# A change to a kernel

A Trainium2 kernel in raw Bass. Each change is traced through the code before it is run; then its result is given, and at the end why.

## The inputs

The reference program's inputs, by name, type and shape:

~~~text
x: float32 [4, 512, 128]
ctx_1024: float32 [4, 32, 128]
mask_1_bf0: bool [1]
L0_attn_Wq: float32 [128, 1024]
L0_attn_Wk: float32 [128, 1024]
L0_attn_Wv: float32 [128, 1024]
L0_attn_Wg: float32 [128, 1024]
L0_attn_Wa: float32 [128, 16]
L0_attn_ba: float32 [16]
L0_attn_Wo: float32 [1024, 128]
L0_attn_gn_w: float32 [1024]
L0_attn_gn_b: float32 [1024]
L0_xattn_W1: float32 [128, 128]
L0_xattn_b1: float32 [128]
L0_xattn_W2: float32 [128, 128]
L0_xattn_b2: float32 [128]
L0_xattn_W3: float32 [128, 128]
L0_ffn_Wqkv: float32 [6, 128, 3072]
L0_ffn_q_scale: float32 [6, 64]
L0_ffn_k_scale: float32 [6, 64]
L0_ffn_Wo: float32 [6, 1024, 128]
L0_ffn_ln_g: float32 [6, 128]
L0_ffn_ln_b: float32 [6, 128]
L0_ffn_W1: float32 [6, 128, 682]
L0_ffn_b1: float32 [6, 682]
L0_ffn_W2: float32 [6, 341, 128]
L0_ffn_b2: float32 [6, 128]
~~~

## The kernel

This version passes the check below. Parts that the changes do not touch are left out, as marked.

~~~python
import numpy as np
import concourse.bass as bass
from concourse import mybir
F32 = mybir.dt.float32
ALU = mybir.AluOpType
ACT = mybir.ActivationFunctionType
AX = mybir.AxisListType.X
PARTS = 128
def due(value):
    return not isinstance(value, int) or value > 0
def carver(arena):
    at = [0]
    def carve(*shape):
        n = int(np.prod(shape))
        a = at[0]
        at[0] += n
        v = arena[:, a:a + n]
        if len(shape) == 2:
            v = v.rearrange('p (a b) -> p a b', b=shape[1])
        if len(shape) == 3:
            v = v.rearrange('p (a b c) -> p a b c', b=shape[1], c=shape[2])
        return v
    return carve
def decoder(nc, io, LAYERS=6):
    BATCHES = 4
    SEQ = 512
    BLOCKS = 4
    FFN_PASSES = LAYERS * BATCHES
    ALL_BLOCKS = FFN_PASSES * BLOCKS
    def sb(name, shape):
        return nc.alloc_sbuf_tensor(name, shape, F32)
# ... lines 32 to 40 left out
    rotary_base = sb('base', [PARTS, 4, 4, 64])
    qk_scales = sb('scl', [PARTS, 4, LAYERS, 64])
    ident = sb('ident', [PARTS, PARTS])
    mean_w = sb('mean_w', [PARTS, PARTS])
    centre_w = sb('centre_w', [PARTS, PARTS])
    window_mask = sb('mask', [PARTS, 2, 64])
    tiny = sb('tiny', [PARTS, 2])
    arena = sb('work', [PARTS, 32000])
    cv = carver(arena)
    squares = cv(2, 1024)
    cos_part = cv(2, 1024)
    sin_part = cv(2, 1024)
    qk_norm = cv(2, 1024)
    sq_sums = sb('SS', [PARTS, 2, 16])
# ... lines 55 to 80 left out
    av = carver(arena)
    q_act = av(8, SEQ)
    k_act = av(8, SEQ)
    gate_act = av(8, SEQ)
    attn_heads = av(8, SEQ)
    v_chunk = av(1024)
    seg_operand = av(16, 128)
    pair_decay = av(16, 128)
    pair_scores = av(16, 128)
    head_decay = av(8, 128)
    q_decayed = av(8, 128)
    k_decayed = av(1024)
    state = av(8, 64)
# ... lines 94 to 96 left out
    log_alpha = av(256)
    tail_decay = av(16, 16)
    triangles = av(2, 128)
# ... lines 100 to 105 left out
    w_alpha = av(16)
    b_alpha = av(16)
    ones = av(128)
    x_residual = sb('X0', [PARTS, BATCHES * SEQ])
    ctx_t = av(128)
    w_cross = av(3, 128)
    b_cross = av(2)
# ... lines 113 to 123 left out
    ident_bf16 = nc.alloc_sbuf_tensor('ident_bf16', [PARTS, 128], BF16)
    window_bf16 = nc.alloc_sbuf_tensor('wmb', [PARTS, 2, 64], BF16)
    causal_bf16_mask = nc.alloc_sbuf_tensor('mkb', [PARTS, 128], BF16)
    psum = nc.alloc_psum_tensor('ps', [PARTS, 8, 512], F32)
# ... lines 128 to 132 left out
    x_loaded = nc.alloc_semaphore('x_loaded')
    wq_loaded = nc.alloc_semaphore('wq_loaded')
    wk_loaded = nc.alloc_semaphore('wk_loaded')
    wv_loaded = nc.alloc_semaphore('wv_loaded')
    wo_loaded = nc.alloc_semaphore('wo_loaded')
    w1_loaded = nc.alloc_semaphore('w1_loaded')
    w2_loaded = nc.alloc_semaphore('w2_loaded')
    constants_loaded = nc.alloc_semaphore('constants_loaded')
    zeroed = nc.alloc_semaphore('zeroed')
    block_shifted = nc.alloc_semaphore('block_shifted')
    q_projected = nc.alloc_semaphore('q_projected')
    k_projected = nc.alloc_semaphore('k_projected')
    q_squared = nc.alloc_semaphore('q_squared')
    k_squared = nc.alloc_semaphore('k_squared')
    k_sums = nc.alloc_semaphore('k_sums')
    sums_clamped = nc.alloc_semaphore('sums_clamped')
    norms_log = nc.alloc_semaphore('norms_log')
    inverse_norms = nc.alloc_semaphore('inverse_norms')
    tables_scaled = nc.alloc_semaphore('tables_scaled')
    q_cos = nc.alloc_semaphore('q_cos')
    q_sin = nc.alloc_semaphore('q_sin')
    k_cos = nc.alloc_semaphore('k_cos')
    k_sin = nc.alloc_semaphore('k_sin')
    q_rotated = nc.alloc_semaphore('q_rotated')
    k_rotated = nc.alloc_semaphore('k_rotated')
    q_normed = nc.alloc_semaphore('q_normed')
    k_normed = nc.alloc_semaphore('k_normed')
    q_turned = nc.alloc_semaphore('q_turned')
    k_turned = nc.alloc_semaphore('k_turned')
    q_turned_copied = nc.alloc_semaphore('q_turned_copied')
    k_turned_copied = nc.alloc_semaphore('k_turned_copied')
    scores_ready = nc.alloc_semaphore('scores_ready')
    scores_max = nc.alloc_semaphore('scores_max')
    scores_shifted = nc.alloc_semaphore('scores_shifted')
    probs_exp = nc.alloc_semaphore('probs_exp')
    probs_sum = nc.alloc_semaphore('probs_sum')
    probs_inverse = nc.alloc_semaphore('probs_inverse')
    probs_ready = nc.alloc_semaphore('probs_ready')
    probs_turned = nc.alloc_semaphore('probs_turned')
    probs_turned_copied = nc.alloc_semaphore('probs_turned_copied')
    heads_turned = nc.alloc_semaphore('heads_turned')
    heads_weighed = nc.alloc_semaphore('heads_weighed')
    heads_copied = nc.alloc_semaphore('heads_copied')
    x_updated = nc.alloc_semaphore('x_updated')
    attn_small_loaded = nc.alloc_semaphore('attn_small_loaded')
    causal_bf16 = nc.alloc_semaphore('causal_bf16')
    attn_projected = nc.alloc_semaphore('attn_projected')
    attn_activated = nc.alloc_semaphore('attn_activated')
    alpha_projected = nc.alloc_semaphore('alpha_projected')
    alpha_abs = nc.alloc_semaphore('alpha_abs')
    alpha_exp = nc.alloc_semaphore('alpha_exp')
    alpha_log = nc.alloc_semaphore('alpha_log')
    alpha_positive = nc.alloc_semaphore('alpha_positive')
    log_alpha_ready = nc.alloc_semaphore('log_alpha_ready')
    tail_sums = nc.alloc_semaphore('tail_sums')
    tail_decays = nc.alloc_semaphore('tail_decays')
    chunk_values = nc.alloc_semaphore('chunk_values')
    chunk_values_copied = nc.alloc_semaphore('chunk_values_copied')
    segment_operand = nc.alloc_semaphore('segment_operand')
    segment_sums = nc.alloc_semaphore('segment_sums')
    segment_decays = nc.alloc_semaphore('segment_decays')
    chunk_keys = nc.alloc_semaphore('chunk_keys')
    chunk_keys_decayed = nc.alloc_semaphore('chunk_keys_decayed')
    head_sums = nc.alloc_semaphore('head_sums')
    head_decays = nc.alloc_semaphore('head_decays')
    queries_decayed = nc.alloc_semaphore('queries_decayed')
    chunk_scores = nc.alloc_semaphore('chunk_scores')
    chunk_scores_decayed = nc.alloc_semaphore('chunk_scores_decayed')
    chunk_out = nc.alloc_semaphore('chunk_out')
    chunk_out_copied = nc.alloc_semaphore('chunk_out_copied')
    state_update = nc.alloc_semaphore('state_update')
    state_ready = nc.alloc_semaphore('state_ready')
    state_decayed = nc.alloc_semaphore('state_decayed')
    norm_stats = nc.alloc_semaphore('norm_stats')
    norm_aggregated = nc.alloc_semaphore('norm_aggregated')
    group_means = nc.alloc_semaphore('group_means')
    mean_offsets = nc.alloc_semaphore('mean_offsets')
    mean_offsets_squared = nc.alloc_semaphore('mean_offsets_squared')
    group_spread = nc.alloc_semaphore('group_spread')
    group_variances = nc.alloc_semaphore('group_variances')
    group_log = nc.alloc_semaphore('group_log')
    group_inverse = nc.alloc_semaphore('group_inverse')
    group_scale = nc.alloc_semaphore('group_scale')
    group_shift = nc.alloc_semaphore('group_shift')
    group_bias = nc.alloc_semaphore('group_bias')
    heads_normed = nc.alloc_semaphore('heads_normed')
    heads_gated = nc.alloc_semaphore('heads_gated')
    attn_out = nc.alloc_semaphore('attn_out')
    ln_input = nc.alloc_semaphore('ln_input')
    ln_mean = nc.alloc_semaphore('ln_mean')
    ln_centred = nc.alloc_semaphore('ln_centred')
    ln_squared = nc.alloc_semaphore('ln_squared')
    ln_variance = nc.alloc_semaphore('ln_variance')
    ln_log = nc.alloc_semaphore('ln_log')
    ln_inverse = nc.alloc_semaphore('ln_inverse')
    ln_done = nc.alloc_semaphore('ln_done')
    ctx_keys = nc.alloc_semaphore('ctx_keys')
    ctx_keys_copied = nc.alloc_semaphore('ctx_keys_copied')
    ctx_folded = nc.alloc_semaphore('ctx_folded')
    ctx_copied = nc.alloc_semaphore('ctx_copied')
    ctx_bias = nc.alloc_semaphore('ctx_bias')
    ctx_values = nc.alloc_semaphore('ctx_values')
    cross_logits = nc.alloc_semaphore('cross_logits')
    cross_max = nc.alloc_semaphore('cross_max')
    cross_shifted = nc.alloc_semaphore('cross_shifted')
    cross_exp = nc.alloc_semaphore('cross_exp')
    cross_sum = nc.alloc_semaphore('cross_sum')
    cross_inverse = nc.alloc_semaphore('cross_inverse')
    cross_probs = nc.alloc_semaphore('cross_probs')
    cross_turned = nc.alloc_semaphore('cross_turned')
    cross_turned_copied = nc.alloc_semaphore('cross_turned_copied')
    cross_out = nc.alloc_semaphore('cross_out')
    heads_turned_copied = nc.alloc_semaphore('heads_turned_copied')
    attn_projected_out = nc.alloc_semaphore('attn_projected_out')
    x_plus_attn = nc.alloc_semaphore('x_plus_attn')
    ffn_shifted = nc.alloc_semaphore('ffn_shifted')
    ffn_centred = nc.alloc_semaphore('ffn_centred')
    ffn_squared = nc.alloc_semaphore('ffn_squared')
    ffn_variance = nc.alloc_semaphore('ffn_variance')
    ffn_log = nc.alloc_semaphore('ffn_log')
    ffn_inverse = nc.alloc_semaphore('ffn_inverse')
    ffn_normed = nc.alloc_semaphore('ffn_normed')
    ffn_input = nc.alloc_semaphore('ffn_input')
    hidden_ready = nc.alloc_semaphore('hidden_ready')
    gate_gelu = nc.alloc_semaphore('gate_gelu')
    hidden_gated = nc.alloc_semaphore('hidden_gated')
    ffn_out = nc.alloc_semaphore('ffn_out')
    out_stored = nc.alloc_semaphore('out_stored')
    attn_wq_loaded = nc.alloc_semaphore('attn_wq_loaded')
    attn_wk_loaded = nc.alloc_semaphore('attn_wk_loaded')
    attn_wg_loaded = nc.alloc_semaphore('attn_wg_loaded')
    attn_wv_loaded = nc.alloc_semaphore('attn_wv_loaded')
    attn_wo_loaded = nc.alloc_semaphore('attn_wo_loaded')
    norm_consts_loaded = nc.alloc_semaphore('norm_consts_loaded')
    alpha_biased = nc.alloc_semaphore('alpha_biased')
    inter_done = nc.alloc_semaphore('inter_done')
    x_plus_out = nc.alloc_semaphore('x_plus_out')
    values_ready = nc.alloc_semaphore('values_ready')
    values_copied = nc.alloc_semaphore('values_copied')
    windows_loaded = nc.alloc_semaphore('windows_loaded')
    mask_ready = nc.alloc_semaphore('mask_ready')
    HIDDEN_CHUNKS = [128, 128, 85]
    def upto_all(count):
        return min(count, ALL_BLOCKS) if isinstance(count, int) else count
    def stages(g):
        n = g % 4
        f = g // 4 - (1 if n > 1 else 2)
        return (n, f if 0 <= f < FFN_PASSES else None, g < ALL_BLOCKS, 1 <= g <= ALL_BLOCKS, 2 <= g <= ALL_BLOCKS + 1, 3 <= g <= ALL_BLOCKS + 2)
    with nc.Block() as block:
        @block.sync
        def _(sp):
            sp.dma_start(x_all[:, :], io['x']).then_inc(x_loaded, 16)
            for t, k in ((triangles, 'tri'), (w_alpha, 'a_wa'), (b_alpha, 'a_ba'), (ones, 'ones'), (ctx_t, 'ctx'), (w_cross, 'x_w'), (b_cross, 'x_b')):
                sp.dma_start(t, io[k].rearrange('o h -> (o h)').partition_broadcast(PARTS) if k == 'a_ba' else io[k]).then_inc(attn_small_loaded, 16)
            sp.dma_start(w_q[:, :], io['a_wq']).then_inc(attn_wq_loaded, 16)
            sp.dma_start(w_k[:, :], io['a_wk']).then_inc(attn_wk_loaded, 16)
            sp.dma_start(w_gate[:, :], io['a_wg']).then_inc(attn_wg_loaded, 16)
            for t, k in ((ident[:], 'ident'), (head_mean_w, 'bd'), (norm_affine, 'a_gn')):
                sp.dma_start(t, io[k]).then_inc(norm_consts_loaded, 16)
# ... lines 292 to 303 left out
            def ffn_w(l):
                sp.dma_start(w_o[:, :, :], io['wo'][l].rearrange('(c p) n -> p c n', p=PARTS)).then_inc(wo_loaded, 16)
            def w1(l):
                sp.dma_start(w_1[:, :], io['w1'][l]).then_inc(w1_loaded, 16)
            def w2(l):
                sp.dma_start(w_2[:, 0:2, :], io['w2'][l, 0:256, :].rearrange('(c p) n -> p c n', p=PARTS)).then_inc(w2_loaded, 16)
                sp.dma_start(w_2[0:85, 2, :], io['w2'][l, 256:341, :]).then_inc(w2_loaded, 16)
# ... lines 311 to 313 left out
            def windows(m, j):
                own = v_rows[:, j % 2, :]
                before = v_rows[:, (j + 1) % 2, :]
                sp.wait_ge(values_copied, m + 1)
                for q in range(2):
                    at = 64 * q
                    cols = slice(512 * q, 512 * q + 512)
                    for w in range(1, 4):
                        sp.dma_start(v_win[at:at + 64, j % 2, w, :], own[32 * w - 32:32 * w + 32, cols]).then_inc(windows_loaded, 16)
                    sp.dma_start(v_win[at + 32:at + 64, j % 2, 0, :], own[0:32, cols]).then_inc(windows_loaded, 16)
                    sp.dma_start(v_win[at:at + 32, j % 2, 0, :], zero_rows[0:32, :] if j % 4 == 0 else before[96:128, cols]).then_inc(windows_loaded, 16)
# ... lines 325 to 352 left out
            for b in range(BATCHES):
                sp.wait_ge(ln_done, lf + b + 1)
                sp.dma_start(io['out'][:, b * SEQ:(b + 1) * SEQ], x_all[:, b * SEQ:(b + 1) * SEQ]).then_inc(out_stored, 16)
            sp.wait_ge(out_stored, 16 * BATCHES)
        @block.tensor
        def _(pe):
            mm = nc.tensor.matmul
            def ln(k):
                pe.wait_ge(ln_input, k - 3)
                mm(psum[:, 0, :], mean_w[:, :], normed[:, :], start=True, stop=True).then_inc(ln_mean, 1)
                pe.wait_ge(ln_squared, k + 1)
                mm(psum[:, 1, :], mean_w[:, :], spread[:, :], start=True, stop=True).then_inc(ln_variance, 1)
            def attn_setup():
                pe.wait_ge(x_loaded, 16)
                pe.wait_ge(attn_small_loaded, 16 * 7)
                for k in range(16):
                    m = mm(psum[:, 4, k * 16:k * 16 + 16], x_all[:, k * 128:k * 128 + 128], w_alpha, start=True, stop=True)
                m.then_inc(alpha_projected, 1)
                mm(psum[:, 0, 0:128], w_cross[:, 0, :], ctx_t, start=True, stop=True).then_inc(ctx_keys, 1)
                mm(psum[:, 3, 0:128], ctx_t, w_cross[:, 2, :], start=True, stop=True).then_inc(ctx_values, 1)
                pe.wait_ge(ctx_keys_copied, 1)
                mm(psum[:, 1, 0:128], w_cross[:, 1, :], ctx_k, start=True, stop=True).then_inc(ctx_folded, 1)
                mm(psum[0:1, 2, 0:128], b_cross[:, 0:1], ctx_k, start=True, stop=True).then_inc(ctx_bias, 1)
            def attn_project(b, t):
                w = (w_q, w_k, w_gate)[t // 8]
                i = 24 * b + t
                if t >= 4:
                    pe.wait_ge(attn_activated, i - 3)
                elif b:
                    pe.wait_ge(chunk_scores_decayed, 8 * b - (t < 2))
                mm(psum[:, t % 4, :], w[:, t % 8 * 128:t % 8 * 128 + 128], x_all[:, b * SEQ:b * SEQ + SEQ], start=True, stop=True).then_inc(attn_projected, 1)
            def group_mean(b):
                pe.wait_ge(norm_aggregated, b + 1)
                mm(psum[:, 5, 0:8], head_mean_w, chan_mean_var[:, :, 0], start=True, stop=True).then_inc(group_means, 1)
            def group_variance(b):
                pe.wait_ge(group_spread, b + 1)
                mm(psum[:, 5, 8:16], head_mean_w, group_vars[:, 0, :], start=True, stop=True).then_inc(group_variances, 1)
            def attn_output(b, c):
                if c == 0:
                    pe.wait_ge(chunk_out_copied, 4 * b + 4)
                pe.wait_ge(heads_gated, 8 * b + c + 1)
                m = mm(psum[:, 7, :], w_o[:, c, :], attn_heads[:, c, :], start=c == 0, stop=c == 7)
                if c == 7:
                    m.then_inc(attn_out, 1)
            def segments(k, half):
                n = k % 4
                if n == 0:
                    pe.wait_ge(attn_activated, 6 * k + 22 + 2 * half)
                else:
                    pe.wait_ge(chunk_scores_decayed, 2 * k - 1 + half)
                for j in (2 * half, 2 * half + 1):
                    mm(psum[:, j, :], ident_bf16[:, :], causal_bf16_mask[:, :].unsqueeze(1).broadcast_to([PARTS, 4, 128]), start=True, stop=False)
                    m = mm(psum[:, j, :], triangles[:, 1, :], seg_operand[:, 4 * j:4 * j + 4, :], start=False, stop=True)
                m.then_inc(segment_sums, 1)
            def pair_products(k, half):
                n = k % 4
                nn = slice(n * 128, n * 128 + 128)
                pe.wait_ge(segment_decays, 2 * k + 1 + half)
                for c in range(4):
                    for q in range(2):
                        m = mm(psum[:, 2 * half + q, c * 128:c * 128 + 128], k_act[64 * q:64 * q + 64, 4 * half + c, nn], q_act[64 * q:64 * q + 64, 4 * half + c, nn], start=True, stop=True)
                m.then_inc(chunk_scores, 1)
            def chunk(b, n):
                k = 4 * b + n
                xc = x_all[:, k * 128:k * 128 + 128]
                nn = slice(n * 128, n * 128 + 128)
                pe.wait_ge(segment_operand, k + 1)
                segments(k, 0)
                if due(3 * b + min(n, 3)):
# ... lines 422 to 430 left out
                if due(k):
                    pe.wait_ge(chunk_out_copied, k)
                if n < 3:
                    for c in range(8):
# ... lines 435 to 465 left out
                            m = mm(psum[64 * q:64 * q + 64, 4, c * 64:c * 64 + 64], k_decayed[:, c * 128 + q * 64:c * 128 + q * 64 + 64], v_chunk[:, c * 128 + q * 64:c * 128 + q * 64 + 64], start=True, stop=True)
                    m.then_inc(state_update, 1)
            def attention():
                attn_setup()
                pe.wait_ge(log_alpha_ready, 1)
                mm(psum[:, 5, 0:256], triangles[:, 1, :], log_alpha, start=True, stop=True).then_inc(tail_sums, 1)
                pe.wait_ge(ctx_copied, 3)
                for b in range(BATCHES):
                    for t in range(16):
                        if b == 0 and t == 0:
                            pe.wait_ge(attn_wq_loaded, 16)
                        if b == 0 and t == 8:
                            pe.wait_ge(attn_wk_loaded, 16)
                        if b and t == 8:
                            group_mean(b - 1)
                        if b and t == 12:
                            group_variance(b - 1)
                        attn_project(b, t)
                    if b == 0:
                        pe.wait_ge(attn_wg_loaded, 16)
                        pe.wait_ge(norm_consts_loaded, 16 * 3)
                        pe.wait_ge(attn_wv_loaded, 16)
                        pe.wait_ge(attn_wo_loaded, 16)
                    for c in range(8):
                        if b:
                            attn_output(b - 1, c)
                        attn_project(b, 16 + c)
                    if b == 0:
                        pe.wait_ge(causal_bf16, 2)
                        pe.wait_ge(tail_decays, 1)
                    for n in range(4):
                        chunk(b, n)
            def norm_mean(i, bank, at):
                if i < 4:
                    pe.wait_ge(x_plus_out, i + 1)
                else:
                    pe.wait_ge(ln_input, i - 3)
                mm(psum[:, bank, :], mean_w[:, :], at, start=True, stop=True).then_inc(ln_mean, 1)
            def norm_variance(i, bank):
                pe.wait_ge(ln_squared, i + 1)
                mm(psum[:, bank, :], mean_w[:, :], ln_spread_buf[:, i % 4, :], start=True, stop=True).then_inc(ln_variance, 1)
            def cross():
                last = BATCHES - 1
# ... lines 509 to 537 left out
            def step(g, n, f, a, b, c, d):
                par0 = (n - 1) % 2
                nb = (n - 1) % 4
                early = isinstance(g, int) and g < 3
                def project(R, w, half, at):
                    return mm(R[:, half, :], x_shift[:, 32 + at * 128:160 + at * 128], w[:, half * 512:half * 512 + 512], start=True, stop=True)
                def turn(R, src):
                    for t in range(8):
                        m = nc.tensor.transpose(flat(R)[:, t * 128:t * 128 + 128], src[:, t * 128:t * 128 + 128], ident[:, :])
                    return m
                def hid(k):
                    M = HIDDEN_CHUNKS[k]
                    mm(bank_f[0:M, 0, :], w_1[:, 341 + k * 128:341 + k * 128 + M], ffn_in[:, :], start=True, stop=True)
                    mm(bank_f[0:M, 1, :], w_1[:, k * 128:k * 128 + M], ffn_in[:, :], start=True, stop=True).then_inc(hidden_ready, 1)
# ... lines 552 to 678 left out
        def _(act):
            A = nc.scalar.activation
            LNEXP = 'natural_log_exp_and_others'
            nc.scalar.preload_act_table_set(LNEXP)
            def ln(k):
                act.wait_ge(ln_centred, k + 1)
                A(spread[:, :], centred[:, :], ACT.Square).then_inc(ln_squared, 1)
                act.wait_ge(ln_variance, k + 1)
                A(spread[:, :], psum[:, 1, :], ACT.Ln, bias=tiny[:, 0:1]).then_inc(ln_log, 1)
                act.wait_ge(ln_log, k + 1)
                A(spread[:, :], spread[:, :], ACT.Exp, scale=-0.5).then_inc(ln_inverse, 1)
            def attn_activate(b, t):
                act.wait_ge(attn_projected, 24 * b + t + 1)
                if b and t >= 16:
                    act.wait_ge(heads_gated, 8 * (b - 1) + t - 15)
                if b and t == 0:
                    act.wait_ge(chunk_scores, 8 * b)
                if b and t == 8:
                    act.wait_ge(chunk_keys, 3 * b)
                A((q_act, k_act, gate_act)[t // 8][:, t % 8, :], psum[:, t % 4, :], ACT.Silu if t < 16 else ACT.Sigmoid).then_inc(attn_activated, 1)
            def group_inverse_std(b):
                act.wait_ge(group_variances, b + 1)
                A(group_vars[:, 1, :], psum[:, 5, 8:16], ACT.Ln, bias=tiny[:, 0:1]).then_inc(group_log, 1)
                act.wait_ge(group_log, b + 1)
                A(group_vars[:, 1, :], group_vars[:, 1, :], ACT.Exp, scale=-0.5).then_inc(group_inverse, 1)
            def pair_decays(k, half):
                act.wait_ge(segment_sums, 2 * k + 1 + half)
                if k:
                    act.wait_ge(chunk_scores_decayed, 2 * k - 1 + half)
                A(pair_decay[:, 8 * half:8 * half + 8, :], psum[:, 2 * half:2 * half + 2, :].rearrange('p a (b c) -> p (a b) c', c=128), ACT.Exp).then_inc(segment_decays, 1)
# ... lines 709 to 731 left out
            def attention():
                act.wait_ge(alpha_biased, 1)
                A(alpha_soft, alpha_sum, ACT.Abs).then_inc(alpha_abs, 1)
                act.wait_ge(alpha_abs, 1)
                A(alpha_soft, alpha_soft, ACT.Exp, scale=-1.0).then_inc(alpha_exp, 1)
                act.wait_ge(alpha_exp, 1)
                A(alpha_soft, alpha_soft, ACT.Ln, bias=1.0).then_inc(alpha_log, 1)
                act.wait_ge(tail_sums, 1)
                A(tail_decay.rearrange('p a b -> p (a b)'), psum[:, 5, 0:256], ACT.Exp).then_inc(tail_decays, 1)
                for b in range(BATCHES):
                    for t in range(8):
                        attn_activate(b, t)
                    if b:
                        nc.scalar.preload_act_table_set(LNEXP)
                        group_inverse_std(b - 1)
                    for t in range(8, 24):
                        attn_activate(b, t)
                    nc.scalar.preload_act_table_set(LNEXP)
                    for n in range(4):
                        chunk(b, n)
            def norm_square(i):
                act.wait_ge(ln_centred, i + 1)
                A(ln_spread_buf[:, i % 4, :], ln_centred_buf[:, i % 4, :], ACT.Square).then_inc(ln_squared, 1)
            def norm_inverse(i, bank):
                act.wait_ge(ln_variance, i + 1)
                A(ln_spread_buf[:, i % 4, :], psum[:, bank, :], ACT.Ln, bias=tiny[:, 0:1]).then_inc(ln_log, 1)
                act.wait_ge(ln_log, i + 1)
                A(ln_spread_buf[:, i % 4, :], ln_spread_buf[:, i % 4, :], ACT.Exp, scale=-0.5).then_inc(ln_inverse, 1)
# ... lines 760 to 778 left out
            def step(g, n, f, a, b, c, d):
                def gelu(k):
                    M = HIDDEN_CHUNKS[k]
                    act.wait_ge(hidden_ready, 3 * f + k + 1)
                    if k == 0:
                        if due(f):
                            act.wait_ge(hidden_gated, 3 * f)
                    A(gate[0:M, k, :], bank_f[0:M, 0, :], ACT.Gelu, bias=layer_vecs[0:M, bass.ds(f // 4 * 9 + 3 + k, 1)]).then_inc(gate_gelu, 1)
                def exponentials():
                    act.wait_ge(scores_shifted, g - 1)
                    if due(g - 2):
                        act.wait_ge(probs_turned, g - 2)
                    A(probs[:, :, :, :], scores_sb[:, :, :, :], ACT.Exp).then_inc(probs_exp, 1)
# ... lines 792 to 881 left out
        def _(dve):
            V = nc.vector
            h16 = lambda ap: ap.rearrange('p (h d) -> p h d', d=64)
            def step(g, n, f, a, b, c, d):
                def hh(k):
                    M = HIDDEN_CHUNKS[k]
                    dve.wait_ge(gate_gelu, 3 * f + k + 1)
                    if k == 0:
                        if due(f):
                            dve.wait_ge(ffn_out, f)
                    V.scalar_tensor_tensor(out=hidden[0:M, k, :], in0=bank_f[0:M, 1, :], scalar=layer_vecs[0:M, bass.ds(f // 4 * 9 + k, 1)], in1=gate[0:M, k, :], op0=ALU.add, op1=ALU.mult).then_inc(hidden_gated, 1)
                def rotary(j, src, cos_done, sin_done, sin_free):
                    V.tensor_tensor(h16(cos_part[:, j, :]), h16(flat(src)), rotary_tabs[:, bass.ds(g // 16 * 1024 + (8 * j + n) * 64, 64)].unsqueeze(1).broadcast_to([PARTS, 16, 64]), ALU.mult).then_inc(cos_done, 1)
                    if due(g):
                        dve.wait_ge(sin_free, g)
                    halves = lambda ap: ap.rearrange('p (h s d) -> p h s d', s=2, d=32)
                    V.tensor_tensor(halves(sin_part[:, j, :]), halves(flat(src))[:, :, ::-1, :], rotary_tabs[:, bass.ds(g // 16 * 1024 + (8 * j + 4 + n) * 64, 64)].rearrange('p (s d) -> p s d', d=32).unsqueeze(1).broadcast_to([PARTS, 16, 2, 32]), ALU.mult).then_inc(sin_done, 1)
# ... lines 899 to 924 left out
                if a:
# ... lines 926 to 929 left out
                    if due(g):
                        dve.wait_ge(norms_log, g)
                    V.tensor_scalar(sq_clamped[:, :], sq_sums[:, :, :].rearrange('p a b -> p (a b)'), 1e-24, None, ALU.max).then_inc(sums_clamped, 1)
                if f is not None and n == 3:
                    dve.wait_ge(ffn_inverse, f + 1)
                    if due(f):
                        dve.wait_ge(ffn_input, f)
                    V.tensor_tensor(normed[:, :], bank_f[:, 1, :], spread[:, :], ALU.mult).then_inc(ffn_normed, 1)
                if f is not None and n == 0:
                    hh(2)
                if b:
# ... lines 941 to 944 left out
                    if due(g - 1):
                        dve.wait_ge(probs_exp, g - 1)
                    V.tensor_tensor(scores_sb[:, :, :, :], by_head(bank_y), row_max[:, :].rearrange('p (c q) -> p c q', q=2).unsqueeze(3).broadcast_to([PARTS, 8, 2, 64]), ALU.subtract).then_inc(scores_shifted, 1)
                if d:
                    dve.wait_ge(attn_projected_out, g - 2)
                    xc = x_all[:, bass.ds((g - 3) % 16 * 128, 128)]
                    V.tensor_tensor(xc, bank_f[:, 0, 0:128], xc, ALU.add).then_inc(x_plus_attn, 1)
            def ln(k, dst, dst2=None):
                dve.wait_ge(ln_mean, k + 1)
                V.tensor_tensor(centred[:, :], normed[:, :], psum[:, 0, :], ALU.subtract).then_inc(ln_centred, 1)
                dve.wait_ge(ln_inverse, k + 1)
                V.tensor_tensor(dst, centred[:, :], spread[:, :], ALU.mult).then_inc(ln_done, 1)
            def cross_setup():
                dve.wait_ge(ctx_keys, 1)
                V.tensor_scalar(ctx_k, psum[:, 0, 0:128], b_cross[:, 1:2], None, ALU.add).then_inc(ctx_keys_copied, 1)
                dve.wait_ge(ctx_values, 1)
                V.tensor_copy(ctx_v, psum[:, 3, 0:128]).then_inc(ctx_copied, 1)
                dve.wait_ge(ctx_folded, 1)
                V.tensor_copy(ctx_k_folded, psum[:, 1, 0:128]).then_inc(ctx_copied, 1)
                dve.wait_ge(ctx_bias, 1)
                V.tensor_copy(ctx_k_bias[0:1, :], psum[0:1, 2, 0:128]).then_inc(ctx_copied, 1)
            def chunk(b, n):
                k = 4 * b + n
                nn = slice(n * 128, n * 128 + 128)
                if n < 3:
                    dve.wait_ge(chunk_keys, 3 * b + n + 1)
                    dve.wait_ge(tail_decays, 1)
                    if due(3 * b + n):
                        dve.wait_ge(state_update, 3 * b + n)
                    V.tensor_tensor(k_decayed.rearrange('p (h d) -> p h d', d=64), flat(psum[:, 6:8, :]).rearrange('p (h d) -> p h d', d=64), tail_decay[:, k, :].unsqueeze(2).broadcast_to([PARTS, 16, 64]), ALU.mult).then_inc(chunk_keys_decayed, 1)
                if n > 0:
                    dve.wait_ge(head_decays, 3 * b + n)
                    dve.wait_ge(chunk_out, k)
                    V.tensor_tensor(q_decayed, q_act[:, :, nn], head_decay, ALU.mult).then_inc(queries_decayed, 1)
                for half in range(2):
                    dve.wait_ge(chunk_scores, 2 * k + 1 + half)
                    if half == 0 and k:
                        dve.wait_ge(chunk_out, k)
                    V.tensor_tensor(pair_scores[:, 8 * half:8 * half + 8, :].rearrange('p (q c) k -> p q c k', q=2), psum[:, 2 * half:2 * half + 2, :].rearrange('p q (c k) -> p q c k', k=128), pair_decay[:, 8 * half:8 * half + 8, :].rearrange('p (c q) k -> p q c k', q=2), ALU.mult).then_inc(chunk_scores_decayed, 1)
                if n == 0:
                    dve.wait_ge(state_update, 3 * b + 1)
                    V.tensor_copy(state, psum[:, 4, :].rearrange('p (c d) -> p c d', d=64)).then_inc(state_ready, 1)
                elif n < 3:
                    dve.wait_ge(inter_done, 3 * b + n)
                    V.tensor_tensor(state, state, head_decay[:, :, 127:128].broadcast_to([PARTS, 8, 64]), ALU.mult).then_inc(state_decayed, 1)
                    dve.wait_ge(state_update, 3 * b + n + 1)
                    dve.wait_ge(state_decayed, 2 * b + n)
                    V.tensor_tensor(state, state, psum[:, 4, :].rearrange('p (c d) -> p c d', d=64), ALU.add).then_inc(state_ready, 1)
                dve.wait_ge(chunk_out_copied, k + 1)
                if n == 0 and b:
                    dve.wait_ge(norm_aggregated, b)
                for c in range(8):
                    m = V.bn_stats(chan_stats[:, c, 6 * n:6 * n + 6], attn_heads[:, c, nn])
                m.then_inc(norm_stats, 1)
            def group_scales(b):
                dve.wait_ge(norm_stats, 4 * b + 4)
                for c in range(8):
                    m = V.bn_aggr(chan_mean_var[:, c, :], chan_stats[:, c, :])
                m.then_inc(norm_aggregated, 1)
                dve.wait_ge(group_means, b + 1)
                dve.wait_ge(norm_aggregated, b + 1)
                V.tensor_tensor(group_tmp[:, 0:8], chan_mean_var[:, :, 0], psum[:, 5, 0:8], ALU.subtract).then_inc(mean_offsets, 1)
                V.tensor_copy(group_tmp[:, 16:24], psum[:, 5, 0:8])
                dve.wait_ge(mean_offsets, b + 1)
                V.tensor_tensor(group_tmp[:, 8:16], group_tmp[:, 0:8], group_tmp[:, 0:8], ALU.mult).then_inc(mean_offsets_squared, 1)
                dve.wait_ge(mean_offsets_squared, b + 1)
                V.tensor_tensor(group_vars[:, 0, :], group_tmp[:, 8:16], chan_mean_var[:, :, 1], ALU.add).then_inc(group_spread, 1)
            def group_affine(b):
                dve.wait_ge(group_inverse, b + 1)
                V.tensor_tensor(group_tmp[:, 24:32], group_vars[:, 1, :], norm_affine[:, 0, :], ALU.mult).then_inc(group_scale, 1)
                dve.wait_ge(group_scale, b + 1)
                V.tensor_tensor(group_tmp[:, 32:40], group_tmp[:, 24:32], group_tmp[:, 16:24], ALU.mult).then_inc(group_shift, 1)
                dve.wait_ge(group_shift, b + 1)
                V.tensor_tensor(group_tmp[:, 40:48], norm_affine[:, 1, :], group_tmp[:, 32:40], ALU.subtract).then_inc(group_bias, 1)
            def gate_heads(b):
                for c in range(8):
                    if b < BATCHES - 1:
                        dve.wait_ge(group_bias, b + 1)
                        V.tensor_scalar(attn_heads[:, c, :], attn_heads[:, c, :], group_tmp[:, 24 + c:25 + c], group_tmp[:, 40 + c:41 + c], ALU.mult, ALU.add).then_inc(heads_normed, 1)
                    dve.wait_ge(heads_normed, 8 * b + c + 1)
                    V.tensor_tensor(attn_heads[:, c, :], attn_heads[:, c, :], gate_act[:, c, :], ALU.mult).then_inc(heads_gated, 1)
            def add_output(b):
                dve.wait_ge(attn_out, b + 1)
                xb = x_all[:, b * SEQ:b * SEQ + SEQ]
                V.tensor_tensor(xb, xb, psum[:, 7, :], ALU.add).then_inc(x_plus_out, 1)
            def attention():
                dve.wait_ge(attn_small_loaded, 16 * 7)
                V.tensor_scalar(causal_bf16_mask[:, :], triangles[:, 0, :], -1.0, 1e+30, ALU.add, ALU.mult).then_inc(causal_bf16, 1)
                dve.wait_ge(alpha_projected, 1)
                h = lambda ap: ap.rearrange('p (k h) -> p k h', h=16)
                V.tensor_tensor(h(alpha_sum), h(psum[:, 4, 0:256]), b_alpha.unsqueeze(1).broadcast_to([PARTS, 16, 16]), ALU.add).then_inc(alpha_biased, 1)
                cross_setup()
                dve.wait_ge(alpha_abs, 1)
                V.tensor_scalar(alpha_sum, alpha_sum, -1.0, 0.0, ALU.mult, ALU.min).then_inc(alpha_positive, 1)
                dve.wait_ge(alpha_positive, 1)
                dve.wait_ge(alpha_log, 1)
                V.tensor_tensor(log_alpha, alpha_sum, alpha_soft, ALU.subtract).then_inc(log_alpha_ready, 1)
                dve.wait_ge(norm_consts_loaded, 16 * 3)
                V.tensor_copy(ident_bf16[:, :], ident[:, :]).then_inc(causal_bf16, 1)
                for b in range(BATCHES):
                    if b:
                        group_scales(b - 1)
                        group_affine(b - 1)
                        gate_heads(b - 1)
                        add_output(b - 1)
                    for n in range(4):
                        chunk(b, n)
            def norm_centre(i, bank, at):
                dve.wait_ge(ln_mean, i + 1)
                V.tensor_tensor(ln_centred_buf[:, i % 4, :], at, psum[:, bank, :], ALU.subtract).then_inc(ln_centred, 1)
            def norm_scale(i, to):
                dve.wait_ge(ln_inverse, i + 1)
                V.tensor_tensor(to, ln_centred_buf[:, i % 4, :], ln_spread_buf[:, i % 4, :], ALU.mult).then_inc(ln_done, 1)
            def cross():
                last = BATCHES - 1
# ... lines 1060 to 1075 left out
                dve.wait_ge(cross_exp, 1)
                V.tensor_reduce(cross_stat, heads16(cross_p), AX, ALU.add).then_inc(cross_sum, 1)
                dve.wait_ge(cross_sum, 1)
                V.reciprocal(cross_stat, cross_stat).then_inc(cross_inverse, 1)
                dve.wait_ge(cross_inverse, 1)
                V.tensor_tensor(heads16(cross_p), heads16(cross_p), per_head(cross_stat), ALU.mult).then_inc(cross_probs, 1)
                dve.wait_ge(cross_turned, 1)
                V.tensor_copy(cross_p_t, psum[:, 5, :]).then_inc(cross_turned_copied, 1)
                for b in range(BATCHES):
                    dve.wait_ge(cross_out, b + 1)
                    V.tensor_tensor(ln_out_buf[:, b, :], ln_out_buf[:, b, :], psum[:, b, :], ALU.add).then_inc(ln_input, 1)
                for b in range(BATCHES):
                    norm_centre(4 + b, 4 + b, ln_out_buf[:, b, :])
                for b in range(BATCHES):
                    norm_scale(4 + b, xb(b))
                    dve.wait_ge(ln_done, 5 + b)
                    V.tensor_copy(x_residual[:, b * SEQ:b * SEQ + SEQ], xb(b)).then_inc(x_updated, 1)
            attention()
            dve.wait_ge(constants_loaded, 16 * 9)
# ... lines 1095 to 1098 left out
            for b in range(4):
# ... lines 1100 to 1102 left out
                dve.wait_ge(x_updated, FFN_PASSES + 4)
                V.tensor_tensor(normed[:, :], x_all[:, b * 512:b * 512 + 512], x_residual[:, b * 512:b * 512 + 512], ALU.add).then_inc(ln_input, 1)
                ln(o, x_all[:, b * 512:b * 512 + 512])
        @block.gpsimd
        def _(pool):
            U = nc.gpsimd
            h16 = lambda ap: ap.rearrange('p (h d) -> p h d', d=64)
            for j, (ap, v) in enumerate(((x_shift[:, 0:32], 0.0), (x_shift[64:128, 32:33], 0.0), (ffn_x[64:128, 0:1], 0.0), (tiny[:, 0:1], 1e-05), (k_t[:, :, 0:32], 0.0), (zero_rows[0:32, :], 0.0))):
                if due(j):
                    pool.wait_ge(zeroed, j)
                U.memset(ap, v).then_inc(zeroed, 1)
            def stage(g, n):
                bt = g // 4
                o = bt % 4 * 512
                if due(g - 3):
                    pool.wait_ge(values_ready, g - 3)
                pool.wait_ge(x_updated, bt + 1)
                U.tensor_copy(x_shift[0:64, 32 + n * 128:160 + n * 128], x_all[0:64, bass.ds(o + n * 128, 128)]).then_inc(block_shifted, 1)
                k = 1 if n == 0 else 0
                pool.wait_ge(block_shifted, g * 2 + 1)
                U.tensor_copy(x_shift[64:128, 32 + n * 128 + k:160 + n * 128], x_all[64:128, bass.ds(o + n * 128 + k - 1, 128 - k)]).then_inc(block_shifted, 1)
            def scale_tables(layer):
                t = rotary_tabs[:, layer * 1024:layer * 1024 + 1024].rearrange('p (j n d) -> p j n d', j=4, n=4)
                U.tensor_tensor(t, rotary_base[:, :, :, :], qk_scales[:, :, layer, :].unsqueeze(2).broadcast_to([PARTS, 4, 4, 64]), ALU.mult).then_inc(tables_scaled, 1)
            def step(g, n, f, a, b, c, d):
                if c:
                    pool.wait_ge(probs_inverse, g - 1)
                    e3 = probs[:, :, :, :].rearrange('p c q k -> p (c q) k')
                    U.tensor_tensor(e3, e3, row_inv[:, :].unsqueeze(2).broadcast_to([PARTS, 16, 64]), ALU.mult).then_inc(probs_ready, 1)
                if a:
                    pool.wait_ge(block_shifted, 2 * g + 2)
                    pool.wait_ge(q_cos, g + 1)
                    pool.wait_ge(q_sin, g + 1)
                    U.tensor_tensor(cos_part[:, 0, :], cos_part[:, 0, :], sin_part[:, 0, :], ALU.add).then_inc(q_rotated, 1)
                    if not isinstance(g, int) or g < ALL_BLOCKS - 1:
                        pool.wait_ge(q_rotated, g + 1)
                        stage(g + 1, (n + 1) % 4)
                        pool.wait_ge(block_shifted, 2 * g + 4)
                    pool.wait_ge(k_cos, g + 1)
                    pool.wait_ge(k_sin, g + 1)
                    U.tensor_tensor(cos_part[:, 1, :], cos_part[:, 1, :], sin_part[:, 1, :], ALU.add).then_inc(k_rotated, 1)
                    for j, (turned, rotated, normed_) in enumerate(((q_turned, q_rotated, q_normed), (k_turned, k_rotated, k_normed))):
                        pool.wait_ge(inverse_norms, g + 1)
                        pool.wait_ge(rotated, g + 1)
                        if due(g):
                            pool.wait_ge(turned, g)
                        U.tensor_tensor(h16(qk_norm[:, j, :]), h16(cos_part[:, j, :]), inv_norms[:, j, :].unsqueeze(2).broadcast_to([PARTS, 16, 64]), ALU.mult).then_inc(normed_, 1)
            def attention():
                pool.wait_ge(log_alpha_ready, 1)
                for k in range(16):
                    if k:
                        pool.wait_ge(segment_sums, 2 * k)
                    U.tensor_tensor(seg_operand, triangles[:, 0, :].unsqueeze(1).broadcast_to([PARTS, 16, 128]), log_alpha[:, k * 16:k * 16 + 16].unsqueeze(2).broadcast_to([PARTS, 16, 128]), ALU.mult).then_inc(segment_operand, 1)
            pool.wait_ge(x_loaded, 16)
            pool.wait_ge(zeroed, 6)
            pool.wait_ge(attn_small_loaded, 16 * 7)
            attention()
            stage(0, 0)
            pool.wait_ge(block_shifted, 2)
            pool.wait_ge(ln_done, 8)
            pool.wait_ge(constants_loaded, 16 * 9)
            scale_tables(0)
            pool.wait_ge(tables_scaled, 1)
            for g in range(ALL_BLOCKS + 6):
                step(g, *stages(g))
                if 1 <= g < LAYERS:
                    scale_tables(g)
def shape_constants():
    n, dh = (512, 64)
    half = np.arange(0, dh, 2, dtype=np.float32)
# ... lines 1173 to 1183 left out
    rotary_base = tb.reshape(4, 4, 128, 64).transpose(2, 0, 1, 3).copy()
    q = np.arange(128) % 32
    k = np.arange(64)
    ok = (k[None, :] >= q[:, None]) & (k[None, :] <= q[:, None] + 32)
    m1 = np.where(ok, 0, -1e+30).astype(np.float32)
    m0 = m1.copy()
    m0[0:32, 0:32] = -1e+30
    a = np.arange(128)
    tri = np.stack([a[:, None] <= a[None, :], a[:, None] > a[None, :]], 1).astype(np.float32)
    bd = (a[:, None] // 64 == a[None, :] // 64).astype(np.float32) / 64
    return dict(base=rotary_base, mask=np.stack([m0, m1], 1).copy(), ident=np.eye(128, dtype=np.float32), mean_w=np.full((128, 128), 1 / 128, np.float32), centre_w=(np.eye(128) - 1 / 128).astype(np.float32), tri=tri, bd=bd, ones=np.ones((128, 128), np.float32))
def layout(a, LAYERS=6):
    layer_vecs = np.zeros((128, LAYERS, 9), np.float32)
    for l in range(LAYERS):
        for k, M in enumerate((128, 128, 85)):
            layer_vecs[:M, l, k] = a['L0_ffn_b1'][l, k * 128:k * 128 + M]
            layer_vecs[:M, l, 3 + k] = a['L0_ffn_b1'][l, 341 + k * 128:341 + k * 128 + M]
        layer_vecs[:, l, 6] = a['L0_ffn_ln_g'][l]
        layer_vecs[:, l, 7] = a['L0_ffn_ln_b'][l]
        layer_vecs[:, l, 8] = a['L0_ffn_b2'][l]
    sw = lambda v: np.concatenate([v[:, 32:], v[:, :32]], 1).copy()
    c = np.ascontiguousarray
    return dict(shape_constants(), x=c(a['x'].reshape(2048, 128).T), vec=layer_vecs.reshape(128, -1), qs=a['L0_ffn_q_scale'], qs_sw=sw(a['L0_ffn_q_scale']), ks=a['L0_ffn_k_scale'], ks_sw=sw(a['L0_ffn_k_scale']), wqkv=a['L0_ffn_Wqkv'], wo=a['L0_ffn_Wo'], w1=a['L0_ffn_W1'], w2=a['L0_ffn_W2'], a_wq=a['L0_attn_Wq'], a_wk=a['L0_attn_Wk'], a_wv=a['L0_attn_Wv'], a_wg=a['L0_attn_Wg'], a_wo=a['L0_attn_Wo'], a_wa=a['L0_attn_Wa'], a_ba=a['L0_attn_ba'].reshape(1, 16), a_gn=c(np.stack([a['L0_attn_gn_w'], a['L0_attn_gn_b']]).reshape(2, 8, 128).transpose(2, 0, 1)), ctx=c(a['ctx_1024'].reshape(128, 128).T), x_w=c(np.stack([a['L0_xattn_W2'].T, a['L0_xattn_W1'], a['L0_xattn_W3'].T], 1)), x_b=c(np.stack([a['L0_xattn_b1'], a['L0_xattn_b2']], 1)))
def kernel(**inputs):
# ... lines 1208 to 1213 left out
    io = {name[3:]: nc.dram_tensor(name, a.shape, _mybir.dt.from_np(a.dtype), kind="ExternalInput").ap()
          for name, a in arrays.items()}
    io["out"] = nc.dram_tensor("out_0_dram", (128, 2048), _mybir.dt.from_np(_np.dtype("float32")), kind="ExternalOutput").ap()
    decoder(nc, io)
    r = _run(nc, [arrays], core_ids=[0])
    got = r.results[0]["out_0_dram"]
    return _np.ascontiguousarray(got.T).reshape(4, 512, 128)
~~~

## The check

Each version is built for the chip and then run in the instruction-level simulator with its race detector on. The run must end, and the outputs must be finite and agree with the reference within bounds. A version can fail by a data race, a semaphore race, a deadlock, NaN or inf, wrong values, a read of memory that it has not written, or a refusal by the build. The simulator fills memory that was never written with NaN and refuses most reads of bytes that still belong to an earlier tile.

## Change 1, to the kernel above

~~~diff
--- before.py
+++ after.py
@@ -45,7 +45,7 @@
     centre_w = sb('centre_w', [PARTS, PARTS])
     window_mask = sb('mask', [PARTS, 2, 64])
     tiny = sb('tiny', [PARTS, 2])
-    arena = sb('work', [PARTS, 32000])
+    arena = sb('work', [PARTS, 32200])
     cv = carver(arena)
     squares = cv(2, 1024)
     cos_part = cv(2, 1024)
@@ -84,7 +84,11 @@
     gate_act = av(8, SEQ)
     attn_heads = av(8, SEQ)
     v_chunk = av(1024)
-    seg_operand = av(16, 128)
+    rank_rows = av(SEQ)
+    rank_weights = av(SEQ)
+    rank_operand = av(2, 4, 128)
+    rank_consts = av(8)
+    rank_spread = av(SEQ)
     pair_decay = av(16, 128)
     pair_scores = av(16, 128)
     head_decay = av(8, 128)
@@ -271,6 +275,9 @@
     values_copied = nc.alloc_semaphore('values_copied')
     windows_loaded = nc.alloc_semaphore('windows_loaded')
     mask_ready = nc.alloc_semaphore('mask_ready')
+    rank_sums = nc.alloc_semaphore('rank_sums')
+    ranks_ready = nc.alloc_semaphore('ranks_ready')
+    ranks_spread = nc.alloc_semaphore('ranks_spread')
     HIDDEN_CHUNKS = [128, 128, 85]
     def upto_all(count):
         return min(count, ALL_BLOCKS) if isinstance(count, int) else count
@@ -282,7 +289,7 @@
         @block.sync
         def _(sp):
             sp.dma_start(x_all[:, :], io['x']).then_inc(x_loaded, 16)
-            for t, k in ((triangles, 'tri'), (w_alpha, 'a_wa'), (b_alpha, 'a_ba'), (ones, 'ones'), (ctx_t, 'ctx'), (w_cross, 'x_w'), (b_cross, 'x_b')):
+            for t, k in ((triangles, 'tri'), (w_alpha, 'a_wa'), (b_alpha, 'a_ba'), (ones, 'ones'), (ctx_t, 'ctx'), (w_cross, 'x_w'), (b_cross, 'x_b'), (rank_consts, 'rank')):
                 sp.dma_start(t, io[k].rearrange('o h -> (o h)').partition_broadcast(PARTS) if k == 'a_ba' else io[k]).then_inc(attn_small_loaded, 16)
             sp.dma_start(w_q[:, :], io['a_wq']).then_inc(attn_wq_loaded, 16)
             sp.dma_start(w_k[:, :], io['a_wk']).then_inc(attn_wk_loaded, 16)
@@ -364,7 +371,7 @@
                 mm(psum[:, 1, :], mean_w[:, :], spread[:, :], start=True, stop=True).then_inc(ln_variance, 1)
             def attn_setup():
                 pe.wait_ge(x_loaded, 16)
-                pe.wait_ge(attn_small_loaded, 16 * 7)
+                pe.wait_ge(attn_small_loaded, 16 * 8)
                 for k in range(16):
                     m = mm(psum[:, 4, k * 16:k * 16 + 16], x_all[:, k * 128:k * 128 + 128], w_alpha, start=True, stop=True)
                 m.then_inc(alpha_projected, 1)
@@ -394,15 +401,24 @@
                 m = mm(psum[:, 7, :], w_o[:, c, :], attn_heads[:, c, :], start=c == 0, stop=c == 7)
                 if c == 7:
                     m.then_inc(attn_out, 1)
+            def rank_sum(b):
+                if b:
+                    pe.wait_ge(chunk_out_copied, 4 * b)
+                pe.wait_ge(ranks_spread, b + 1)
+                for n in range(4):
+                    m = mm(psum[:, 6, n * 128:n * 128 + 128], rank_spread[:, n * 128:n * 128 + 128], triangles[:, 0, :], start=True, stop=True)
+                m.then_inc(rank_sums, 1)
             def segments(k, half):
                 n = k % 4
                 if n == 0:
+                    pe.wait_ge(ranks_ready, k // 2 + 2)
                     pe.wait_ge(attn_activated, 6 * k + 22 + 2 * half)
                 else:
                     pe.wait_ge(chunk_scores_decayed, 2 * k - 1 + half)
                 for j in (2 * half, 2 * half + 1):
                     mm(psum[:, j, :], ident_bf16[:, :], causal_bf16_mask[:, :].unsqueeze(1).broadcast_to([PARTS, 4, 128]), start=True, stop=False)
-                    m = mm(psum[:, j, :], triangles[:, 1, :], seg_operand[:, 4 * j:4 * j + 4, :], start=False, stop=True)
+                for j in (2 * half, 2 * half + 1):
+                    m = mm(psum[:, j, :], rank_weights[32 * j:32 * j + 8, n * 128:n * 128 + 128], rank_operand[32 * j:32 * j + 8, n % 2, :, :], start=False, stop=True)
                 m.then_inc(segment_sums, 1)
             def pair_products(k, half):
                 n = k % 4
@@ -469,6 +485,7 @@
                 attn_setup()
                 pe.wait_ge(log_alpha_ready, 1)
                 mm(psum[:, 5, 0:256], triangles[:, 1, :], log_alpha, start=True, stop=True).then_inc(tail_sums, 1)
+                rank_sum(0)
                 pe.wait_ge(ctx_copied, 3)
                 for b in range(BATCHES):
                     for t in range(16):
@@ -480,6 +497,8 @@
                             group_mean(b - 1)
                         if b and t == 12:
                             group_variance(b - 1)
+                        if b and t == 3:
+                            rank_sum(b)
                         attn_project(b, t)
                     if b == 0:
                         pe.wait_ge(attn_wg_loaded, 16)
@@ -996,6 +1015,13 @@
                 for c in range(8):
                     m = V.bn_stats(chan_stats[:, c, 6 * n:6 * n + 6], attn_heads[:, c, nn])
                 m.then_inc(norm_stats, 1)
+            def rank(b):
+                dve.wait_ge(rank_sums, b + 1)
+                if b:
+                    dve.wait_ge(segment_operand, 4 * b)
+                    dve.wait_ge(segment_sums, 8 * b)
+                V.tensor_scalar(rank_rows, psum[:, 6, :], rank_consts[:, 4:5], rank_consts[:, 5:6], ALU.mult, ALU.add).then_inc(ranks_ready, 1)
+                V.tensor_scalar(rank_weights, psum[:, 6, :], rank_consts[:, 6:7], rank_consts[:, 7:8], ALU.mult, ALU.add).then_inc(ranks_ready, 1)
             def group_scales(b):
                 dve.wait_ge(norm_stats, 4 * b + 4)
                 for c in range(8):
@@ -1028,7 +1054,7 @@
                 xb = x_all[:, b * SEQ:b * SEQ + SEQ]
                 V.tensor_tensor(xb, xb, psum[:, 7, :], ALU.add).then_inc(x_plus_out, 1)
             def attention():
-                dve.wait_ge(attn_small_loaded, 16 * 7)
+                dve.wait_ge(attn_small_loaded, 16 * 8)
                 V.tensor_scalar(causal_bf16_mask[:, :], triangles[:, 0, :], -1.0, 1e+30, ALU.add, ALU.mult).then_inc(causal_bf16, 1)
                 dve.wait_ge(alpha_projected, 1)
                 h = lambda ap: ap.rearrange('p (k h) -> p k h', h=16)
@@ -1042,6 +1068,7 @@
                 dve.wait_ge(norm_consts_loaded, 16 * 3)
                 V.tensor_copy(ident_bf16[:, :], ident[:, :]).then_inc(causal_bf16, 1)
                 for b in range(BATCHES):
+                    rank(b)
                     if b:
                         group_scales(b - 1)
                         group_affine(b - 1)
@@ -1150,12 +1177,17 @@
             def attention():
                 pool.wait_ge(log_alpha_ready, 1)
                 for k in range(16):
-                    if k:
-                        pool.wait_ge(segment_sums, 2 * k)
-                    U.tensor_tensor(seg_operand, triangles[:, 0, :].unsqueeze(1).broadcast_to([PARTS, 16, 128]), log_alpha[:, k * 16:k * 16 + 16].unsqueeze(2).broadcast_to([PARTS, 16, 128]), ALU.mult).then_inc(segment_operand, 1)
+                    if k % 4 == 0:
+                        if k:
+                            pool.wait_ge(rank_sums, k // 4)
+                        U.tensor_copy(rank_spread.rearrange('p (a s i) -> p a s i', s=8, i=4), log_alpha[:, k * 16:k * 16 + 64].rearrange('p (a i) -> p a i', i=4).unsqueeze(2).broadcast_to([PARTS, 16, 8, 4])).then_inc(ranks_spread, 1)
+                    pool.wait_ge(ranks_ready, k // 4 * 2 + 1)
+                    if k > 1:
+                        pool.wait_ge(segment_sums, 2 * k - 2)
+                    U.tensor_tensor(rank_operand[:, k % 2, :, :], rank_rows[:, k % 4 * 128:k % 4 * 128 + 128].unsqueeze(1).broadcast_to([PARTS, 4, 128]), rank_consts[:, 0:4].unsqueeze(2).broadcast_to([PARTS, 4, 128]), ALU.mult).then_inc(segment_operand, 1)
             pool.wait_ge(x_loaded, 16)
             pool.wait_ge(zeroed, 6)
-            pool.wait_ge(attn_small_loaded, 16 * 7)
+            pool.wait_ge(attn_small_loaded, 16 * 8)
             attention()
             stage(0, 0)
             pool.wait_ge(block_shifted, 2)
@@ -1190,8 +1222,10 @@
     m0[0:32, 0:32] = -1e+30
     a = np.arange(128)
     tri = np.stack([a[:, None] <= a[None, :], a[:, None] > a[None, :]], 1).astype(np.float32)
+    row = a % 32
+    rank = np.concatenate([(row[:, None] % 4 == np.arange(4)[None, :]) & (row[:, None] < 8), np.stack([row < 4, (row >= 4) & (row < 8), -1.0 * ((row >= 4) & (row < 8)), row < 4], 1)], 1).astype(np.float32)
     bd = (a[:, None] // 64 == a[None, :] // 64).astype(np.float32) / 64
-    return dict(base=rotary_base, mask=np.stack([m0, m1], 1).copy(), ident=np.eye(128, dtype=np.float32), mean_w=np.full((128, 128), 1 / 128, np.float32), centre_w=(np.eye(128) - 1 / 128).astype(np.float32), tri=tri, bd=bd, ones=np.ones((128, 128), np.float32))
+    return dict(base=rotary_base, mask=np.stack([m0, m1], 1).copy(), ident=np.eye(128, dtype=np.float32), mean_w=np.full((128, 128), 1 / 128, np.float32), centre_w=(np.eye(128) - 1 / 128).astype(np.float32), tri=tri, rank=rank, bd=bd, ones=np.ones((128, 128), np.float32))
 def layout(a, LAYERS=6):
     layer_vecs = np.zeros((128, LAYERS, 9), np.float32)
     for l in range(LAYERS):
~~~

### Trace

1. Hunks, in order.
- `arena` goes from 32000 to 32200 fp32 columns.
- `seg_operand` (2048 columns) is replaced by `rank_rows` 512, `rank_weights` 512, `rank_operand` 2x4x128, `rank_consts` 8, `rank_spread` 512.
- Three new semaphores: `rank_sums`, `ranks_ready`, `ranks_spread`.
- SP loads an eighth small tensor, `rank`; the waits on `attn_small_loaded` in PE, DVE and Pool go to 16 * 8.
- PE: new `rank_sum(b)` writes bank 6. `segments` gains a `ranks_ready` wait and K=8 matmuls in a second loop. `rank_sum(0)` follows the tail sums, and `rank_sum(b)` comes at t == 3.
- DVE: `rank(b)` comes first in each batch.
- Pool: `rank_spread` copies every fourth k, and `rank_operand` is double buffered.
- Host: the `rank` table, 128x8.

2. Space. New columns: 512 + 512 + 1024 + 8 + 512 = 2568, against 2048, so growth is 520 while the arena grows 200. Printed `av` carves come to about 28600 of the old size; the rest sits in omitted lines, so the total cannot be formed. The arena itself grows 800 bytes per partition. Buffers after `v_chunk` shift by 520 columns; whether that matters to the `cv` buffers sharing the arena depends on omitted carves.

3. Host table. `row = a % 32`. Columns 0-3 are one where row % 4 equals c and row < 8. Column 4 is row < 4, column 5 is rows 4-7, column 6 is -1 on rows 4-7, column 7 is row < 4. The booleans stack with a float, then `astype(np.float32)`, giving [128, 8]. The target `rank_consts` is [128, 8]. `name[3:]` builds io from every array; how `arrays` is filled is left out.

4. Values. `rank_spread` column 128n + 32j + 4s + i holds `log_alpha` for chunk n, head 4j + i, since `a` counts 4n + j. `rank_sum` uses it as the stationary operand against `triangles[:, 0, :]` (p <= i), so bank 6, partition 32j + r, column 128n + i is the running sum of head 4j + r % 4.
- `rank_rows`: rows 0-3 the running sum, rows 4-7 one.
- `rank_weights`: rows 0-3 one, rows 4-7 minus the running sum.
- The K=8 product at (m, c, i) is cum_c[i] - cum_c[m].
The old product summed p > m and p <= i, which is the same for m <= i. For m > i the old sum was 0 and the new one is a positive finite number, but the mask matmul adds -1e30 there, and Exp gives 0 either way. Rounding from subtracting two running sums of 128 terms is small.

5. Shapes. Output [128, 512], stationary [8, 128], moving [8, 4, 128], N = 512, one bank. Operands start at partitions 0, 32, 64, 96. The Trainium skill's TensorE page lists row positions 32i, including 96, for K <= 32, so these are legal. Both operands share the start partition.

6. Can two row tiles write one bank together? The PSUM page warns that different row tiles must not write one bank at the same time. Rank matmul j goes to bank j from row tile 32j alone, so two small tiles never share a bank. The mask matmul before it spans all rows, overlapping every row group, and the order is mask 0, mask 1, rank 0, rank 1. The TensorE page says matmuls start and end in program order. The accumulation lands after its `start=True` in the same bank, with M = 128 covering all four quadrants. `pair_products(k, half)` then waits for `segment_decays`, after both rank matmuls of that half. No collision follows.

7. Bank 6 ownership. Known users in `attention()`: chunk keys (`psum[:, 6:8, :]`, read by DVE) and whatever the omitted chunk lines put there. `rank_sum(b)` for b = 1 waits `chunk_out_copied` >= 4. Chunk 3's output copy follows its earlier copies, and `attn_output` takes bank 7 under the equivalent wait. In the other direction, the next bank-6 writes are in `chunk(b, 0)`, after `segments(k, 0)` waits `pe.wait_ge(ranks_ready, k // 2 + 2)`: k = 0 gives 2, k = 4 gives 4, k = 12 gives 8. `rank(b)` raises it to exactly 2b + 2 after both bank reads. Between t == 3 and the chunk, PE writes only banks 0-3, 5 and 7. For b = 0, setup uses banks 0-5. Separated on the printed lines.

8. `rank_spread` reuse. Pool at k = 4 waits `rank_sums` >= 1 (matmuls of batch 0 done), overwrites, and raises `ranks_spread` to 2; PE `rank_sum(1)` waits 2. At k = 12: wait 3, then 4. The increment on the last of four matmuls covers the earlier ones by program-order completion.

9. `rank_rows` and `rank_weights` reuse. `rank(1)` waits `segment_operand` >= 4 (Pool's reads for k = 0..3) and `segment_sums` >= 8 (PE's reads of the weights). `rank(3)`: 12 and 24. Pool reads rows under `ranks_ready` >= 2b + 1: k = 4 needs 3, met only by the first instruction of `rank(1)`. That semaphore has one incrementing engine, in order.

10. `rank_operand` slots. Write k goes to slot k % 2, last read by segments of chunk k - 2. The wait 2k - 2 gives k = 2: 2; k = 7: 12; k = 15: 28, meaning both halves of chunk k - 2. PE reads slot n % 2, the same parity, after `segment_operand` >= k + 1.

11. Deadlock? At the batch boundary, Pool finishes k = 3 on `segment_sums` 4, copies the spread for k = 4 with no DVE help, then blocks on `ranks_ready` 3. PE runs chunk 3, then t = 0..2 on `chunk_scores_decayed`, then `rank_sum(1)`. DVE, past chunk(0, 3), is in `rank(1)` waiting for `rank_sums` 2, `segment_operand` 4 and `segment_sums` 8, all of which arrive without it. `group_mean(0)` at t = 8 needs DVE after `rank(1)`, and `rank_sum(1)` is earlier on PE. ACT owes only earlier work. At the start, PE needs `log_alpha_ready`, then `ranks_spread` 1; DVE reaches `log_alpha_ready` after `cross_setup`, whose inputs PE issued in `attn_setup`. The chain advances.

12. New operands. Pool touches SBUF only; its copy is partition plus 3 free dims, the inner broadcast on the source. DVE has one PSUM tensor and two fp32 pointer scalars, the form `gate_heads` uses. `rank_consts` is loaded under 128 = 16 * 8, the full count, so no partial-DMA ambiguity arises at the printed waits.

13. The removed name. Printed uses of `seg_operand` are all replaced. The chunk lines that form `head_sums` are left out; whether they name it cannot be seen.

14. Weighing. The riskiest new access is `rank_sum(b)` into bank 6, closed by `chunk_out_copied` 4b before and the `ranks_ready` wait in `segments` after. Values agree with the old formula, and no cycle or unordered pair was found. Residual doubt lies in omitted carves and chunk lines. The forecast is a pass.

Verdict before the run: it passes the check (chance of passing: 80 in 100).

### Result

The version passed the check. It also gave the right result on a Trainium2 chip.

## Why change 1 passed

A near version was refused by the build:

~~~text
AssertionError: matmul: the stationary operand (lhsT) lowers to [[32000, 128], [4, 4], [0, 8], [1, 4]], which must be a [K, M] pattern with exactly one free dimension (got 4 dims including the partition dim); slice or rearrange lhsT so its free dims merge (the compiler back end: "RHS AP can only have one free dimension")
  line 362, in decoder: @block.tensor
  line 685, in _: attention()
  line 485, in attention: rank_sum(0)
  line 406, in rank_sum: m = mm(psum[:, 6, k % 4 * 128:k % 4 * 128 + 128], log_alpha[:, k * 16:k * 16 + 16].rearrange('p (r k) -> p r k', k=4).unsqueeze(2).broadcast_to([PARTS, 4, 8, 4]), triangles[:, 0, :], start=True, stop=True)
~~~

From that version to this one:

~~~diff
--- before.py
+++ after.py
@@ -46,5 +46,5 @@
     window_mask = sb('mask', [PARTS, 2, 64])
     tiny = sb('tiny', [PARTS, 2])
-    arena = sb('work', [PARTS, 32000])
+    arena = sb('work', [PARTS, 32200])
     cv = carver(arena)
     squares = cv(2, 1024)
@@ -89,4 +89,5 @@
     rank_operand = av(2, 4, 128)
     rank_consts = av(8)
+    rank_spread = av(SEQ)
     pair_decay = av(16, 128)
     pair_scores = av(16, 128)
@@ -277,4 +278,5 @@
     rank_sums = nc.alloc_semaphore('rank_sums')
     ranks_ready = nc.alloc_semaphore('ranks_ready')
+    ranks_spread = nc.alloc_semaphore('ranks_spread')
     HIDDEN_CHUNKS = [128, 128, 85]
     def upto_all(count):
@@ -403,6 +405,7 @@
                 if b:
                     pe.wait_ge(chunk_out_copied, 4 * b)
-                for k in range(4 * b, 4 * b + 4):
-                    m = mm(psum[:, 6, k % 4 * 128:k % 4 * 128 + 128], log_alpha[:, k * 16:k * 16 + 16].rearrange('p (r k) -> p r k', k=4).unsqueeze(2).broadcast_to([PARTS, 4, 8, 4]), triangles[:, 0, :], start=True, stop=True)
+                pe.wait_ge(ranks_spread, b + 1)
+                for n in range(4):
+                    m = mm(psum[:, 6, n * 128:n * 128 + 128], rank_spread[:, n * 128:n * 128 + 128], triangles[:, 0, :], start=True, stop=True)
                 m.then_inc(rank_sums, 1)
             def segments(k, half):
@@ -1175,4 +1178,8 @@
                 pool.wait_ge(log_alpha_ready, 1)
                 for k in range(16):
+                    if k % 4 == 0:
+                        if k:
+                            pool.wait_ge(rank_sums, k // 4)
+                        U.tensor_copy(rank_spread.rearrange('p (a s i) -> p a s i', s=8, i=4), log_alpha[:, k * 16:k * 16 + 64].rearrange('p (a i) -> p a i', i=4).unsqueeze(2).broadcast_to([PARTS, 16, 8, 4])).then_inc(ranks_spread, 1)
                     pool.wait_ge(ranks_ready, k // 4 * 2 + 1)
                     if k > 1:
~~~

The change could most easily have broken at the stationary operand of `rank_sum`, which needs each head's column eight times over. The line that keeps it legal is `mm(psum[:, 6, n * 128:n * 128 + 128], rank_spread[:, n * 128:n * 128 + 128], triangles[:, 0, :], start=True, stop=True)`: a partition dimension and one contiguous free dimension of 128.

The near version handed `matmul` the repeat itself, `log_alpha[:, k * 16:k * 16 + 16]...unsqueeze(2).broadcast_to([PARTS, 4, 8, 4])`. The message shows it as `[4, 4], [0, 8], [1, 4]` after the partition entry. It also holds 4 * 8 * 4 = 128 columns, but the zero step keeps the dimensions from merging. The rule that `lhsT` must be a [K, M] pattern with exactly one free dimension comes from the message. The traceback stops at `rank_sum(0)`, so nothing later in that version was judged.

Here the Pool `U.tensor_copy(rank_spread...)` writes the repeat out first. The passing code already broadcasts a moving operand, `causal_bf16_mask[:, :].unsqueeze(1).broadcast_to([PARTS, 4, 128])`, so the limit met here is on the stationary side.

The copy's ordering holds through `pe.wait_ge(ranks_spread, b + 1)` and, before the buffer is overwritten, `pool.wait_ge(rank_sums, k // 4)`.

The trace in hindsight. The forecast was right. Steps 4 and 8 carry most weight: the column layout and the `ranks_spread` / `rank_sums` handshake recount correctly. The legality that decided the near version was not tested: step 5 covers only the K=8 matmuls, and step 12 omits the stationary operand's free dimensions.

Step 12 is false at "the inner broadcast on the source": `unsqueeze(2)` puts the repeat of 8 in the middle of three free dimensions, and the innermost is 4 contiguous elements. It is also false that a PSUM tensor with two pointer scalars is "the form `gate_heads` uses": that call reads `attn_heads`, in SBUF.

Steps 2, 3, 7 and 13 rested partly on left-out lines. The pass settles the arena space, the `rank` input and the removed name.

To carry over. When a change gives `matmul` a new stationary operand, reduce its slices and broadcasts to step and count pairs and check that one free dimension remains. A zero-step repeat that leaves a second one can first be written out to a buffer, with waits for both its filling and its reuse.
